# Causal attention with top-2 expert routing, then gated decay layer and feed-forward

A Trainium2 kernel in raw Bass, and a series of changes to it. Each change is traced through the code, then its result is given.

The kernel handles four blocks of 512 tokens: softmax attention over 16 heads in four groups of four, routing to two of eight experts, then a second layer with a decayed state and feed-forward products. For each group the tensor engine projects queries and keys into PSUM, the scalar engine rounds them into `rq` and `rk`, and the vector engine splits them into `QS` and `KS`, whose halves alternate by group. Row scores give the maximum, which is transposed into `QM`; key scores against `QM` are exponentiated into `PT`. Tokens are scattered to expert slots in DRAM by gpsimd, run through the experts with weights loaded by the sync queue, and gathered back. Each engine has one instruction stream, and counting semaphores such as `rs_full`, `rs_free`, `ts_full` and `gathered` order the streams against each other.

## The kernel

This version passes the check below. Parts that the changes do not touch are left out, as marked.

~~~python
from contextlib import ExitStack
import concourse.bass as bass
from concourse import mybir
ALU = mybir.AluOpType
ACT = mybir.ActivationFunctionType
AXX = mybir.AxisListType.X
F32 = mybir.dt.float32
F32R = mybir.dt.float32r
BF16 = mybir.dt.bfloat16
U32 = mybir.dt.uint32
P = 128
NB = 4
TB = 4
SEQ = TB * P
NT = NB * TB
H = 16
DK = P // H
NG = 4
E = 8
TOPK = 2
CAP = int(NB * SEQ * 1.25 / E)
SLOTS = TOPK * CAP
ST = SLOTS // P
HALF = SLOTS // 2
FF = 4
LF = 8
EPS = 1e-5
DUMP = E * SLOTS
NEG = -1e30
NM = 2 * NG
MXU = (0, 1, 3, 5)
OU = (2, 4, 6, 7)
RSU = 1 + 2 * TB
N_CONST = 4 * P + 16 + 2 * NT + 8 + 3
TURN2_AT = 5
COLS = [("ln1_g", 1), ("ln1_b", 1), ("ln2_g", 1), ("ln2_b", 1), ("bq", LF), ("bk", LF), ("bv", LF), ("bg", LF),
        ("decay_logit", LF), ("b1", FF), ("w1_s", FF), ("w2_s", FF), ("h1_s", FF), ("h2_s", FF), ("eb1", E * FF)]
COL = {}
# ... lines 39 to 42 left out
N_COLS = _at
ROWS = ["bo", "b2", "w3_s"] + [f"eb2_{e}" for e in range(E)]
ROW = {n: i for i, n in enumerate(ROWS)}
def TURN(b):
    return b * 3 + 3 if isinstance(b, int) and b == NB - 1 else b * 3 + 4
def VAR(b):
    return b * 4 + 4 if isinstance(b, int) and b == NB - 1 else b * 4 + 6
def build(nc, d):
    ctx = ExitStack()
    with ctx:
        def sb(name, shape, dt=F32):
            return ctx.enter_context(nc.sbuf_tensor(name, shape, dt))
        def sem(name):
            return ctx.enter_context(nc.semaphore(name))
        ps = ctx.enter_context(nc.psum_tensor("ps", [P, 8, 512], F32))
        X = sb("X", [P, NT, P])
# ... lines 59 to 79 left out
        WQS = sb("WQS", [P, H, 4, DK])
        WKS = sb("WKS", [P, H, 4, DK])
        xnT = sb("xnT", [P, NB * SEQ])
        V = sb("V", [P, TB * H, 32])
        rq = sb("rq", [P, SEQ], F32R)
        rk = sb("rk", [P, SEQ], F32R)
        QS = sb("QS", [P, 2, SEQ], F32R)
        KS = sb("KS", [P, 2, SEQ], F32R)
        QM = sb("QM", [P, 2, SEQ], F32R)
        KP = sb("KP", [P, 2, 4, SEQ], F32R)
        mx = sb("mx", [P, TB, 4])
        MX = sb("MX", [P, TB, 4, 32], F32R)
        PT = sb("PT", [P, 4, TB, SEQ])
        rden = sb("rden", [P, TB * 4])
        O = sb("O", [P, TB, P])
        VR = sb("VR", [P, NT, P])
        OG = sb("OG", [P, SEQ])
        OT = sb("OT", [P, SEQ])
        stats = sb("stats", [P, 4, 6])
# ... lines 99 to 115 left out
        pos = sb("pos", [P, 8])
        pos2 = sb("pos2", [P, 8])
        posS = sb("posS", [P, 8], U32)
        posG = sb("posG", [P, 2 * NT], U32)
        dl = sb("dl", [P, TB])
        ex = sb("ex", [P, TB])
        w1t = sb("w1t", [P, TB])
        wts = sb("wts", [P, 2 * NT])
        zero = sb("zero", [P, 10 * P])
        PTflat = PT[:, :, :, :].rearrange("p i j n -> p (i j n)")
        _w, _x = 2 * FF * P, 2 * SLOTS
        W1 = PTflat[:, 0:_w].rearrange("p (s n) -> p s n", s=2)
        W2 = PTflat[:, _w:2 * _w].rearrange("p (s f n) -> p s f n", s=2, f=FF)
        XS = PTflat[:, 2 * _w:2 * _w + _x].rearrange("p (s j n) -> p s j n", s=2, j=ST)
        XST = PTflat[:, 2 * _w + _x:2 * _w + 2 * _x].rearrange("p (s n) -> p s n", s=2)
        HT = sb("HT", [P, 2, FF, SLOTS])
        HTflat = HT[:, :, :, :].rearrange("p s f n -> p (s f n)")
        YS = zero[:, :].rearrange("p (s j n) -> p s j n", s=2, n=P)
        G = HTflat[:, 0:2 * NT * P].rearrange("p (n c) -> p n c", c=P)
        lw = {n: sb("lw_" + n, [P, LF * P]) for n in ("Wq", "Wk", "Wv", "Wg")}
        lwo = sb("lwo", [P, LF, P])
        lw1 = sb("lw1", [P, FF * P])
        lw2 = sb("lw2", [P, FF, P])
        fw1 = sb("fw1", [P, FF * P])
        fw2 = sb("fw2", [P, FF * P])
        fh1 = sb("fh1", [P, FF, FF * P])
        fh2 = sb("fh2", [P, FF, FF * P])
        fw3 = sb("fw3", [P, FF, P])
# ... lines 144 to 147 left out
        aT = sb("aT", [P, SEQ])
        vs = xnT[:, 0:0 + 2 * SEQ].rearrange("p (a n) -> p a n", a=2)
        gs = xnT[:, 2 * SEQ:2 * SEQ + 2 * SEQ].rearrange("p (a n) -> p a n", a=2)
        Vflat = V[:, :, :].rearrange("p n k -> p (n k)")
        kv = OG[:, :]
        st = Vflat[:, 0:0 + 2 * SEQ].rearrange("p (a n) -> p a n", a=2)
        qg = Vflat[:, 2 * SEQ:2 * SEQ + 2 * SEQ].rearrange("p (a n) -> p a n", a=2)
        xp = O[:, :, :]
        aT2 = xn2T[:, :]
        sl = HTflat[:, 2 * NT * P:2 * NT * P + 2 * SEQ].rearrange("p (a n) -> p a n", a=2)
        oT = PT[:, 0:2, :, :].rearrange("p i j n -> p (i j) n")
        hA = PT[:, 2, :, :]
        hB = PT[:, 3, :, :]
        yo = sb("yo", [P, TB, P])
        xs_dram = nc.dram_tensor("xs_dram", [DUMP + TOPK * NB * SEQ, P], F32, kind="Internal").ap()
        ys_dram = nc.dram_tensor("ys_dram", [DUMP, P], F32, kind="Internal").ap()
        x_in = [sem(f"x_in{b}") for b in range(NB)]
        par_in = sem("par_in")
        w0_in = sem("w0_in")
        w1_in = sem("w1_in")
        setup = sem("setup")
        bfc = sem("bfc")
        dve0 = sem("dve0")
        var0, rs0, xn0, tp0, tc0, vp0, vc0 = (sem(n) for n in ("var0", "rs0", "xn0", "tp0", "tc0", "vp0", "vc0"))
        l0 = sem("l0")
        lA = sem("lA")
        rs_full, rs_free = sem("rs_full"), sem("rs_free")
        parts = sem("parts")
        padded = sem("padded")
        mx_done = sem("mx_done")
        m_full, m_done = sem("m_full"), sem("m_done")
        ts_full, exp_done = sem("ts_full"), sem("exp_done")
        pv_done, v_ready = sem("pv_done"), sem("v_ready")
        varA, rsA, xnA = sem("varA"), sem("rsA"), sem("xnA")
        og_done, lT = sem("og_done"), sem("lT")
        e_full, e_done = sem("e_full"), sem("e_done")
        oh_done, dl_done, ex_done, pos_done = sem("oh_done"), sem("dl_done"), sem("ex_done"), sem("pos_done")
        zeroed, scattered = sem("zeroed"), sem("scattered")
        ew_in = [sem(f"ew_in{s}") for s in range(2)]
        xs_in = [sem(f"xs_in{s}") for s in range(2)]
# ... lines 188 to 207 left out
        def tiles(ap):
            return ap.rearrange("p (t n) -> p t n", n=P)
        block = ctx.enter_context(nc.Block())
        @block.sync
        def _(sp):
            x_v = d["x"].rearrange("(b t p) n -> b p t n", t=TB, p=P)
            for b in range(NB):
                sp.dma_start(X[:, b * TB:(b + 1) * TB, :], x_v[b]).then_inc(x_in[b], 16)
                if b == 0:
                    sp.dma_start(const[:, :], d["const"]).then_inc(par_in, 16)
                    sp.dma_start(cols[:, :], d["cols"]).then_inc(par_in, 16)
                    for t, n in ((wq, "WQ"), (wk, "WK"), (wv, "WV"), (wo, "WO"), (wr, "Wr")):
                        sp.dma_start(t[:, :], d[n]).then_inc(w0_in, 16)
            for i, n in enumerate(("bo", "b2", "w3_s")):
                sp.dma_start(rows[:, i, :], d[n].partition_broadcast(P)).then_inc(w1_in, 16)
            for e in range(E):
                sp.dma_start(rows[:, 3 + e, :], d["eb2"][e].partition_broadcast(P)).then_inc(w1_in, 16)
            sp.wait_ge(setup, 3)
            zv = xs_dram[0:DUMP, :].rearrange("(p r) n -> p (r n)", p=P)
            for i in range(4):
                sp.dma_start(zv[:, i * 10 * P:(i + 1) * 10 * P], zero[:, :]).then_inc(zeroed, 16)
            for n in ("Wq", "Wk", "Wv", "Wg"):
                sp.dma_start(lw[n][:, :], d[n]).then_inc(w1_in, 16)
            sp.dma_start(lwo[:, :, :], d["Wo"].rearrange("(f p) n -> p f n", p=P)).then_inc(w1_in, 16)
            for t, n in ((lw1, "W1"), (fw1, "w1_w"), (fw2, "w2_w")):
                sp.dma_start(t[:, :], d[n]).then_inc(w1_in, 16)
            for t, n in ((lw2, "W2"), (fh1, "h1_w"), (fh2, "h2_w"), (fw3, "w3_w")):
                sp.dma_start(t[:, :, :], d[n].rearrange("(f p) n -> p f n", p=P)).then_inc(w1_in, 16)
            with sp.Fori(0, E // 2) as it:
                for s in range(2):
                    x = it * 2 + s
                    sp.wait_ge(pv_done, NB * 2 * NG + 2)
                    sp.wait_ge(y_full, x + 1)
                    sp.dma_start(W1[:, s, :], d["eW1"][bass.ts(x, P), :]).then_inc(ew_in[s], 16)
                    sp.dma_start(W2[:, s, :, :], d["eW2"][bass.ts(x, FF * P), :]
                                 .rearrange("(f p) n -> p f n", p=P)).then_inc(ew_in[s], 16)
                    sp.wait_ge(scattered, 16 * TOPK * NT)
                    sp.wait_ge(xt_full, x + 1)
                    sp.dma_start(XS[:, s, :, :], xs_dram[bass.ts(x, SLOTS), :]
                                 .rearrange("(j p) n -> p j n", p=P)).then_inc(xs_in[s], 16)
            with sp.Fori(0, NB) as b:
                sp.wait_ge(y_out, b + 1)
                sp.dma_start(d["out"][bass.ts(b, SEQ), :].rearrange("(t p) n -> p t n", p=P),
                             yo[:, :, :]).then_inc(out_done, 16)
            sp.wait_ge(out_done, 16 * NB)
        @block.gpsimd
        def _(g):
            g.memset(zero[:, :], 0.0).then_inc(setup, 1)
            g.memset(mhalf[:, :], -0.5).then_inc(setup, 1)
            g.memset(V[:, :, :], 0.0).then_inc(setup, 1)
            g.memset(WQS[:, :, 3:4, :], 0.0).then_inc(setup, 1)
            g.memset(WKS[:, :, 3:4, :], 0.0).then_inc(setup, 1)
            g.memset(onesb[:, :], 1.0).then_inc(setup, 1)
            g.memset(seen[:, TB, :], 0.0).then_inc(setup, 1)
            g.wait_ge(w0_in, 80)
            for c in range(3):
                g.tensor_copy(WQS[:, :, c, :], wq[:, :].rearrange("p (h k) -> p h k", k=DK)).then_inc(setup, 1)
                g.tensor_copy(WKS[:, :, c, :], wk[:, :].rearrange("p (h k) -> p h k", k=DK)).then_inc(setup, 1)
            g.wait_ge(setup, 13)
            g.memset(V[:, :, DK:DK + 1], 1.0).then_inc(setup, 1)
            g.wait_ge(setup, 14)
            def rsqrt(seen_sem, done_sem, value):
                g.wait_ge(seen_sem, value)
                g.tensor_tensor(rstd[:, :], veps[:, :], mhalf[:, :], ALU.pow).then_inc(done_sem, 1)
            for b in range(NB):
                rsqrt(var0, rs0, b + 1)
            def scatter(b):
                g.wait_ge(pos_done, b + 1)
                g.sem_inc(g_paced, 1)
                for t in range(TB):
                    for k in range(TOPK):
                        g.indirect_dma_start(
                            out=xs_dram, out_offset=bass.IndirectOffsetOnAxis(ap=posS[:, 2 * t + k:2 * t + k + 1], axis=0),
                            in_=xn[:, t, :], in_offset=None).then_inc(scattered, 16)
            g.wait_ge(zeroed, 64)
            with g.Fori(0, NB) as b:
                rsqrt(varA, rsA, b + 1)
                scatter(b)
            g.wait_ge(ys_out[0], 16 * E // 2)
            g.wait_ge(ys_out[1], 16 * E // 2)
            def gather(b):
                for i in range(2 * TB):
                    c = b * 2 * TB + i
                    g.indirect_dma_start(
                        out=G[:, c, :], out_offset=None, in_=ys_dram,
                        in_offset=bass.IndirectOffsetOnAxis(ap=posG[:, c:c + 1], axis=0)).then_inc(gathered, 16)
            def gather_end(b):
                g.wait_ge(gathered, 16 * 2 * TB * (b + 1))
                g.sem_inc(rows_here, 1)
            def add_bo(c):
                g.wait_ge(u_in, c + 1)
                g.tensor_tensor(ubo[:, :, :], u[:, :, :],
                                rows[:, ROW["bo"]:ROW["bo"] + 1, :].to_broadcast([P, TB, P]), ALU.add).then_inc(ubo_done, 1)
            def add_b2(c):
                g.wait_ge(rx_in, c + 1)
                g.tensor_tensor(rx[:, :, :], rx[:, :, :],
                                rows[:, ROW["b2"]:ROW["b2"] + 1, :].to_broadcast([P, TB, P]), ALU.add).then_inc(rx_done, 1)
            gather(0)
            gather_end(0)
            rsqrt(varC, rsC, 1)
            rsqrt(varC, rsC, 2)
            add_bo(0)
            gather(1)
            gather_end(1)
            rsqrt(varC, rsC, 3)
            rsqrt(varC, rsC, 4)
            gather(2)
            rsqrt(varC, rsC, 5)
            add_b2(0)
            add_bo(1)
            gather_end(2)
            gather(3)
            gather_end(3)
            def layer1(b, attn, prep):
                rsqrt(varC, rsC, VAR(b))
                if attn:
                    rsqrt(varC, rsC, VAR(b) + 1)
                    add_b2(b + 1)
                if prep:
                    rsqrt(varC, rsC, VAR(b) + 2)
                    rsqrt(varC, rsC, VAR(b) + 3)
                    add_bo(b + 2)
            with g.Fori(0, NB - 2) as b:
                layer1(b, True, True)
            layer1(NB - 2, True, False)
            layer1(NB - 1, False, False)
        @block.scalar
        def _(act):
            act.wait_ge(par_in, 32)
            act.activation(identb[:, :], const[:, 0:P], ACT.Copy).then_inc(bfc, 1)
            act.activation(maskb[:, :], const[:, P:2 * P], ACT.Copy).then_inc(bfc, 1)
            act.activation(maskTb[:, :], const[:, 2 * P:3 * P], ACT.Copy).then_inc(bfc, 1)
            act.activation(trib[:, :], tri_f, ACT.Copy).then_inc(bfc, 1)
            act.activation(decay[:, :], cols[:, COL["decay_logit"]:COL["decay_logit"] + LF], ACT.Sigmoid).then_inc(bfc, 1)
            act.wait_ge(setup, 14)
            for i in range(8):
                ins = act.activation(KP[:, i // 4, i % 4, :], zero[:, 0:SEQ], ACT.Copy)
            ins.then_inc(bfc, 1)
            for b in range(NB):
                act.wait_ge(tp0, b + 1)
                act.activation(xnT[:, b * SEQ:(b + 1) * SEQ], bank[b % 2], ACT.Copy).then_inc(tc0, 1)
                act.wait_ge(vp0, b + 1)
                act.activation(VR[:, b * TB:(b + 1) * TB, :], tiles(bank[2 + b % 2]), ACT.Copy).then_inc(vc0, 1)
            def round_parts(b, g):
                slot = (g * RSU) % 2
                act.wait_ge(rs_full, b * NG * RSU + g * RSU + 1)
                act.activation(rq[:, :], ps[:, 2 * slot, :], ACT.Identity).then_inc(parts, 1)
                act.activation(rk[:, :], ps[:, 2 * slot + 1, :], ACT.Identity, bias=k_one).then_inc(parts, 1)
            def pad(b, g, heads):
                act.wait_ge(rs_free, b * NG * RSU + g * RSU + 3)
                for i in heads:
                    q = slice(32 * i, 32 * i + 32)
                    ins = act.activation(KP[q, g % 2, i, :], KS[q, g % 2, :], ACT.Identity)
                ins.then_inc(padded, 1)
            def gate_exp(tb):
                act.wait_ge(dl_done, tb + 1)
                act.activation(ex[:, :], dl[:, :], ACT.Exp).then_inc(ex_done, 1)
            def store_sums(b, g):
                act.wait_ge(pv_done, b * 2 * NG + 2 * g + 4)
                act.activation(OG[:, :], bank[6], ACT.Identity).then_inc(og_done, 1)
            def attention(b, tail, following):
                act.activation(V[:, :, 0:DK], VR[:, bass.ts(b, TB), :].rearrange("p t (h k) -> p (t h) k", k=DK),
                               ACT.Identity).then_inc(v_ready, 1)
                for g in range(NG):
                    unit = (b, g + 1) if g < NG - 1 else (b + 1, 0) if following else None
                    if unit:
                        round_parts(*unit)
                    for i in range(4):
                        hh = g * 4 + i
                        if i % 2 == 0:
                            act.wait_ge(pv_done, b * 2 * NG + hh // 2 + 1)
                        for j in range(TB):
                            n = hh * TB + j
                            act.wait_ge(ts_full, b * H * TB + n + 1)
                            act.activation(PT[:, i, j, j * P:SEQ], ps[:, 4 + n % 2, 0:SEQ - j * P], ACT.Exp,
                                           scale=float(DK) ** -0.5).then_inc(exp_done, 1)
                        if unit and i < 2:
                            pad(*unit, (2 * i, 2 * i + 1))
                        if g and i == 1:
                            store_sums(b, g - 1)
                    if tail and g == 1:
                        gate_exp(b - 1)
                store_sums(b, NG - 1)
            act.wait_ge(vc0, NB)
            round_parts(0, 0)
            act.wait_ge(bfc, 6)
            pad(0, 0, (0, 1))
            pad(0, 0, (2, 3))
            attention(0, False, True)
            with act.Fori(1, NB - 1) as b:
                attention(b, True, True)
            attention(NB - 1, True, False)
            gate_exp(NB - 1)
            with act.Fori(0, E // 2) as it:
                for s in range(2):
                    x = it * 2 + s
                    for f in range(FF):
                        act.wait_ge(h_full, x * FF + f + 1)
                        act.activation(HT[:, s, f, :].rearrange("p (a n) -> p a n", a=2),
                                       ps[:, 2 * (f % 2):2 * (f % 2) + 2, 0:HALF], ACT.Gelu,
                                       bias=cols[:, bass.ds(x * FF + (COL["eb1"] + f), 1)]).then_inc(h_done, 1)
# ... lines 409 to 411 left out
            def col(name, f=0):
                return cols[:, COL[name] + f:COL[name] + f + 1]
            def turned(n, dst, **kw):
                act.wait_ge(t_full, n)
                act.activation(dst, bank[4], ACT.Identity, **kw).then_inc(t_done, 1)
            def attn_in(n):
                turned(n, aT[:, :], scale=col("ln1_g"), bias=col("ln1_b"))
            def ffn_in(n):
                turned(n, aT2, scale=col("ln2_g"), bias=col("ln2_b"))
            def vg(c, f):
# ... lines 422 to 424 left out
                act.wait_ge(qkvg, c * 4 * LF + 4 * f + 1)
                act.activation(vs[:, f % 2, :], bank[0], ACT.Identity, bias=col("bv", f)).then_inc(v_done, 1)
                act.wait_ge(qkvg, c * 4 * LF + 4 * f + 3)
                act.activation(gs[:, f % 2, :], bank[2], ACT.Sigmoid, bias=col("bg", f)).then_inc(g_done, 1)
            def layer1(b, attn, prep):
                def hidden(n, dst, **kw):
                    act.wait_ge(hid_full, b * 12 + n + 1)
                    act.activation(dst, bank[6 + n % 2], ACT.Gelu, **kw).then_inc(hid_done, 1)
                if attn:
                    vg(b + 1, 0)
                for f in range(FF):
                    hidden(f, hA[:, f, :], bias=col("b1", f))
                if attn:
                    for f in range(1, TURN2_AT):
                        vg(b + 1, f)
                turned(TURN(b), aT2)
                if attn:
                    for f in range(TURN2_AT, LF):
                        vg(b + 1, f)
                for f in range(FF):
                    act.wait_ge(a_full, b * 2 * FF + 2 * f + 1)
                    if f >= 2:
                        act.wait_ge(a_done, b * FF + f - 1)
                    act.activation(sl[:, f % 2, :], bank[f % 2], ACT.Silu, scale=col("w1_s", f)).then_inc(sl_done, 1)
                for f in range(FF):
                    hidden(4 + f, hB[:, f, :], scale=col("h1_s", f))
                if attn:
                    ffn_in(TURN(b) + 1)
                for f in range(FF):
                    hidden(8 + f, hA[:, f, :], scale=col("h2_s", f))
                if prep:
                    attn_in(TURN(b) + 2)
# ... lines 457 to 466 left out
        def _(v):
# ... lines 468 to 476 left out
            class Order:
                def __init__(self, s, n, it):
                    self.s, self.n, self.it, self.k = s, n, it, 0
                def __call__(self, ins):
                    self.k += 1
                    ins.then_inc(self.s, 1)
                    v.wait_ge(self.s, self.it * self.n + self.k)
            def ln_stats(src, link, var_s):
# ... lines 485 to 491 left out
                link(ins)
                v.tensor_scalar(veps[:, :], mv[:, :, 1], EPS, None, ALU.add).then_inc(var_s, 1)
            def ln_apply(src, dst, rs_s, value, done):
                v.wait_ge(rs_s, value)
                for t in range(TB):
                    ins = v.tensor_scalar(dst(t), src(t), mv[:, t, 0:1], rstd[:, t:t + 1], ALU.subtract, ALU.mult)
                ins.then_inc(done, 1)
            def layernorm(src, dst, link, var_s, rs_s, value, done):
                ln_stats(src, link, var_s)
                ln_apply(src, dst, rs_s, value, done)
            o0 = Order(l0, 0, 0)
            for b in range(NB):
                v.wait_ge(x_in[b], 16)
                if b:
                    v.wait_ge(tp0, b)
                layernorm(lambda t: X[:, b * TB + t, :], lambda t: xn[:, t, :], o0, var0, rs0, b + 1, xn0)
            v.wait_ge(setup, 14)
            v.wait_ge(par_in, 32)
            v.memset(MX[:, :, :, :].bitcast(F32), 0.0).then_inc(l0, 1)
            v.wait_ge(l0, 2 * NB + 1)
            NLA = 2 * NG
            NLT = 22
            def make_parts(b, g):
                u0 = g * RSU
                slot = u0 % 2
                v.wait_ge(parts, b * 2 * NG + 2 * g + 2)
                v.scalar_tensor_tensor(out=QS[:, g % 2, :], in0=rq[:, :].bitcast(F32), scalar=q_part,
                                       in1=ps[:, 2 * slot, :], op0=ALU.mult, op1=ALU.add)
                v.scalar_tensor_tensor(out=KS[:, g % 2, :], in0=rk[:, :].bitcast(F32), scalar=k_part,
                                       in1=ps[:, 2 * slot + 1, :], op0=ALU.mult, op1=ALU.add).then_inc(rs_free, 1)
            def row_max(b, g, n):
                t, hp = n // 2, n % 2
                use = g * RSU + 1 + n
                slot = use % 2
                v.wait_ge(rs_full, b * NG * RSU + use + 1)
                v.tensor_reduce(mx[:, t, 2 * hp:2 * hp + 2], ps[:, 2 * slot:2 * slot + 2, 0:(t + 1) * P],
                                AXX, ALU.max).then_inc(rs_free, 1)
            def minus_max(b, g, link):
                v.wait_ge(rs_free, b * NG * RSU + (g + 1) * RSU + 2)
                link(v.tensor_scalar(MX[:, :, :, 24], mx[:, :, :], -1.0, None, ALU.mult))
                v.scalar_tensor_tensor(out=MX[:, :, :, 25], in0=mx[:, :, :], scalar=-1.0,
                                       in1=MX[:, :, :, 24].bitcast(F32), op0=ALU.mult,
                                       op1=ALU.subtract).then_inc(mx_done, 1)
            def add_max(b, g):
                v.wait_ge(m_full, b * NM + MXU[g] + 1)
                v.tensor_tensor(QM[:, g % 2, :], QS[:, g % 2, :].bitcast(F32), tp_bank, ALU.add).then_inc(m_done, 1)
            def attention(b, tail, following):
                link = Order(lA, NLA, b)
                def normalise(g):
                    v.wait_ge(m_full, b * NM + OU[g] + 1)
                    o = tp_bank.rearrange("p (t i k) -> p t i k", t=TB, i=4)
                    rd = rden[:, :].rearrange("p (t i) -> p t i", t=TB)
                    link(v.reciprocal(rd, o[:, :, :, DK]))
                    for t in range(TB):
                        ins = v.tensor_tensor(
                            O[:, t, g * 32:(g + 1) * 32].rearrange("p (i k) -> p i k", k=DK), o[:, t, :, 0:DK],
                            rd[:, t, :].rearrange("p (i a) -> p i a", a=1).to_broadcast([P, 4, DK]), ALU.mult)
                    ins.then_inc(m_done, 1)
                for g in range(NG):
                    minus_max(b, g, link)
                    add_max(b, g)
                    unit = (b, g + 1) if g < NG - 1 else (b + 1, 0) if following else None
                    if unit:
                        make_parts(*unit)
                    for n in range(8):
                        if unit:
                            row_max(*unit, n)
                        if n == 5 and g:
                            normalise(g - 1)
                        if tail and (g, n) in TAIL_AT:
                            tail(TAIL_AT[g, n])
                normalise(NG - 1)
                assert link.k == NLA, link.k
            TAIL_AT = {(0, 1): "turn", (0, 5): "stats", (0, 6): "norm", (1, 1): "turn2", (1, 5): "choose", (2, 1): "place"}
            def tail_of(b):
                link = Order(lT, NLT, b)
                def xt(t):
                    return X[:, bass.ds(b * TB + t, 1), :].rearrange("p a n -> p (a n)")
                def piece(name):
                    parts_of[name]()
                def turn():
                    v.wait_ge(e_full, b * 5 + 1)
                    v.tensor_copy(OT[:, :], tp_bank).then_inc(e_done, 1)
# ... lines 575 to 580 left out
                def norm():
                    v.wait_ge(scattered, b * 16 * TOPK * TB)
                    ln_apply(xt, lambda t: xn[:, t, :], rsA, b + 1, xnA)
                def turn2():
                    v.wait_ge(e_full, b * 5 + 3)
                    v.tensor_copy(xn2T[:, :], tp_bank).then_inc(e_done, 1)
# ... lines 587 to 647 left out
            with v.Fori(0, E // 2) as it:
                for s in range(2):
                    x = it * 2 + s
                    v.wait_ge(xt_full, x + 3)
                    v.tensor_copy(XST[:, s, 0:512], bank[6])
                    v.tensor_copy(XST[:, s, 512:SLOTS], bank[7][:, 0:P]).then_inc(xt_done, 1)
                    v.wait_ge(y_full, x + 3)
                    v.wait_ge(ys_out[s], it * 16)
# ... lines 656 to 658 left out
            def prepare(c, ln, link):
                def tile_x(t):
                    return X[:, bass.ds(c * TB + t, 1), :].rearrange("p a n -> p (a n)")
# ... lines 662 to 670 left out
                def stats1():
                    ln_stats(tile_x, link, varC)
                def apply1(first=isinstance(c, int) and c == 0):
                    if not first:
                        v.wait_ge(ubo_done, c)
                    ln_apply(tile_x, lambda t: u[:, t, :], rsC, ln + 1, u_in)
                def stats2():
                    v.wait_ge(u_in, c + 1)
                    ln_stats(lambda t: u[:, t, :], link, varC)
                def apply2():
                    ln_apply(lambda t: u[:, t, :], lambda t: xp[:, t, :], rsC, ln + 2, lnC)
# ... lines 682 to 706 left out
            def layer1(b, attn, prep, link):
                xb = X[:, bass.ts(b, TB), :]
                def tile_x(t):
                    return X[:, bass.ds(b * TB + t, 1), :].rearrange("p a n -> p (a n)")
                def second():
                    v.wait_ge(row_full, b * 3 + 2)
                    v.wait_ge(rx_done, b + 1)
                    v.tensor_tensor(xb, tiles(bank[5]), rx[:, :, :], ALU.add).then_inc(row_done, 1)
                    v.wait_ge(row_done, b * 3 + 2)
                    ln_stats(tile_x, link, varC)
                def second_apply():
                    ln_apply(tile_x, lambda t: xn[:, t, :], rsC, VAR(b), lnC)
                if attn:
                    attend(b + 1, 0, link)
                    attend(b + 1, 1, link)
                second()
                if attn:
                    attend(b + 1, 2, link)
                second_apply()
                if attn:
                    for f in range(3, LF):
                        attend(b + 1, f, link)
                for f in range(FF):
                    v.wait_ge(a_full, b * 2 * FF + 2 * f + 2)
                    v.wait_ge(sl_done, b * FF + f + 1)
                    v.scalar_tensor_tensor(out=hA[:, f, :], in0=bank[2 + f % 2],
                                           scalar=cols[:, COL["w2_s"] + f:COL["w2_s"] + f + 1],
                                           in1=sl[:, f % 2, :], op0=ALU.mult, op1=ALU.mult).then_inc(a_done, 1)
                if attn:
                    residual(b + 1, b * 3 + 3, VAR(b), link)
                if prep:
                    for piece in prepare(b + 2, VAR(b) + 1, link):
                        piece()
                v.wait_ge(row_full, b * 3 + (4 if attn else 3))
                v.wait_ge(out_done, b * 16)
                v.tensor_tensor(yo[:, :, :], tiles(bank[5]),
                                rows[:, ROW["w3_s"]:ROW["w3_s"] + 1, :].to_broadcast([P, TB, P]),
                                ALU.mult).then_inc(row_done, 1)
                v.wait_ge(row_done, b * 3 + (4 if attn else 3))
                v.tensor_tensor(yo[:, :, :], yo[:, :, :], xb, ALU.add).then_inc(y_out, 1)
            link = Order(lP, 0, 0)
# ... lines 748 to 755 left out
            NLC = LF + 2 + 2 + 2 + 4
# ... lines 757 to 764 left out
        def _(pe):
# ... lines 766 to 772 left out
                    mm = pe.transpose(bank[b % 2][:, t * P:(t + 1) * P], xn[:, t, :], ident)
                mm.then_inc(tp0, 1)
                pe.wait_ge(tc0, b + 1)
                if b >= 2:
                    pe.wait_ge(vc0, b - 1)
                for t in range(TB):
                    c = (b * TB + t) * P
                    mm = pe.matmul(bank[2 + b % 2][:, t * P:(t + 1) * P], xnT[:, c:c + P], wv[:, :], start=True, stop=True)
                mm.then_inc(vp0, 1)
            pe.wait_ge(setup, 14)
            pe.wait_ge(bfc, 4)
            pe.wait_ge(vc0, NB)
            def tail_of(b):
                def piece(name):
                    if name == "turn":
                        for t in range(TB):
                            mm = pe.transpose(tp_bank[:, t * P:(t + 1) * P], O[:, t, :], ident)
                    elif name == "wo":
                        pe.wait_ge(e_done, b * 5 + 1)
                        for t in range(TB):
                            mm = pe.matmul(tp_bank[:, t * P:(t + 1) * P], OT[:, t * P:(t + 1) * P], wo[:, :],
                                           start=True, stop=True)
                    elif name == "turn2":
                        pe.wait_ge(xnA, b + 1)
                        for t in range(TB):
                            mm = pe.transpose(tp_bank[:, t * P:(t + 1) * P], xn[:, t, :], ident)
                    elif name == "logits":
                        pe.wait_ge(e_done, b * 5 + 3)
                        for t in range(TB):
                            mm = pe.matmul(tp_bank[:, t * E:(t + 1) * E], xn2T[:, t * P:(t + 1) * P], wr[:, :],
                                           start=True, stop=True)
                    else:
                        pe.wait_ge(oh_done, b + 1)
                        pe.wait_ge(e_done, b * 5 + 4)
                        for t in range(TB):
                            c = slice(t * 16, (t + 1) * 16)
                            pe.matmul(tp_bank[:, c], trib[:, :], ohb[:, 2 * t:2 * t + 2, :].rearrange("p k e -> p (k e)"),
                                      start=True, stop=False)
                            mm = pe.matmul(tp_bank[:, c], onesb[:, :], seenb[:, t, :], start=False, stop=True)
                    mm.then_inc(e_full, 1)
                return piece
            def slot_of(b, use):
                pe.wait_ge(rs_free, b * NG * RSU + use + 1)
                return use % 2
            def project(b, g):
                s = slot_of(b, g * RSU)
                x = xnT[:, bass.ts(b, SEQ)]
                pe.matmul(ps[:, 2 * s, :], WQS[:, 4 * g:4 * g + 4, :, :].rearrange("p h c k -> p (h c k)"), x,
                          start=True, stop=True)
                pe.matmul(ps[:, 2 * s + 1, :], WKS[:, 4 * g:4 * g + 4, :, :].rearrange("p h c k -> p (h c k)"), x,
                          start=True, stop=True).then_inc(rs_full, 1)
            def row_scores(b, g, n):
                t, hp = n // 2, n % 2
                s = slot_of(b, g * RSU + 1 + n)
                if n == 0:
                    pe.wait_ge(rs_free, b * NG * RSU + g * RSU + 3)
                if n == 4:
                    pe.wait_ge(padded, (b * NG + g) * 2 + 2)
                for a in range(2):
                    i = 2 * hp + a
                    if n < 4:
                        pe.matmul(ps[:, 2 * s + a, 0:(t + 1) * P], QS[32 * i:32 * i + 32, g % 2, t * P:(t + 1) * P],
                                  KS[32 * i:32 * i + 32, g % 2, 0:(t + 1) * P], start=True, stop=False)
                    else:
                        pe.matmul(ps[:, 2 * s + a, 0:(t + 1) * P], QS[:, g % 2, t * P:(t + 1) * P],
                                  KP[:, g % 2, i, 0:(t + 1) * P], start=True, stop=False)
                    mm = pe.matmul(ps[:, 2 * s + a, t * P:(t + 1) * P], identb[:, :], maskb[:, :],
                                   start=False, stop=True)
                mm.then_inc(rs_full, 1)
            def attention(b, tail, following):
                def claim(m, e):
                    pe.wait_ge(m_done, b * NM + m)
                    if tail:
                        pe.wait_ge(e_done, (b - 1) * 5 + e)
                def turn_max(g):
                    claim(MXU[g], (0, 2, 4, 5)[g])
                    pe.wait_ge(mx_done, b * NG + g + 1)
                    for t in range(TB):
                        mm = pe.transpose(tp_bank[:, t * P:(t + 1) * P],
                                          MX[:, t, :, :].rearrange("p i c -> p (i c)").bitcast(F32), ident)
                    mm.then_inc(m_full, 1)
                def key_scores(g, i, js):
                    for j in js:
                        n = (g * 4 + i) * TB + j
                        pe.wait_ge(exp_done, b * H * TB + n + 1)
                        pe.matmul(ps[:, 4 + n % 2, 0:SEQ - j * P], KP[:, g % 2, i, j * P:(j + 1) * P],
                                  QM[:, g % 2, j * P:SEQ], start=True, stop=False)
                        pe.matmul(ps[:, 4 + n % 2, 0:P], identb[:, :], maskTb[:, :],
                                  start=False, stop=True).then_inc(ts_full, 1)
                def values(g, p, js):
                    if 0 in js:
                        pe.wait_ge(exp_done, b * H * TB + (4 * g + 2 * p + 2) * TB + 2)
                        if p == 0:
                            pe.wait_ge(v_ready, b + 1)
                            pe.wait_ge(og_done, b * NG + g)
                    for j in js:
                        for i in (2 * p, 2 * p + 1):
                            mm = pe.matmul(bank[6][32 * i:32 * i + 32, j * P:SEQ], V[:, j * H + g * 4 + i, :],
                                           PT[:, i, j, j * P:SEQ], start=(j == 0), stop=(j == TB - 1),
                                           skip_group_check=True)
                    if TB - 1 in js:
                        mm.then_inc(pv_done, 1)
                def turn_out(g):
                    claim(OU[g], (3, 5, 5, 5)[g])
                    pe.wait_ge(og_done, b * NG + g + 1)
                    for t in range(TB):
                        mm = pe.transpose(tp_bank[:, t * P:(t + 1) * P], OG[:, t * P:(t + 1) * P], ident)
                    mm.then_inc(m_full, 1)
# ... lines 881 to 958 left out
            def project1(c, f):
                for m, (n, done) in enumerate((("Wv", v_done), ("Wk", k_done), ("Wg", g_done), ("Wq", q_done))):
                    pe.wait_ge(done, c * LF + f)
                    pe.matmul(bank[m], lw[n][:, f * P:(f + 1) * P], aT[:, :], start=True, stop=True).then_inc(qkvg, 1)
            def layer1(b, attn, prep):
                def hidden(n, products):
                    pe.wait_ge(hid_done, b * 12 + n)
                    for i, (w, x) in enumerate(products):
                        mm = pe.matmul(bank[6 + n % 2], w, x, start=(i == 0), stop=(i == len(products) - 1))
                    mm.then_inc(hid_full, 1)
                if attn:
                    pe.wait_ge(t_done, TURN(b) - 1)
                    project1(b + 1, 0)
                for f in range(FF):
                    hidden(f, [(lw1[:, f * P:(f + 1) * P], aT2)])
                if attn:
                    project1(b + 1, 1)
                pe.wait_ge(hid_done, b * 12 + 5)
                to_rows(b * 3 + 2, hA, lw2, FF)
                if attn:
                    for f in range(2, TURN2_AT):
                        project1(b + 1, f)
                turn(TURN(b), xn)
                if attn:
                    for f in range(TURN2_AT, LF):
                        project1(b + 1, f)
                pe.wait_ge(t_done, TURN(b))
                for f in range(FF):
                    if f >= 2:
                        pe.wait_ge(sl_done, b * FF + f - 1)
                        pe.wait_ge(a_done, b * FF + f - 1)
                    elif attn:
                        pe.wait_ge((v_done, k_done)[f], (b + 2) * LF)
                        pe.wait_ge((g_done, q_done)[f], (b + 2) * LF)
                    pe.matmul(bank[f % 2], fw1[:, f * P:(f + 1) * P], aT2, start=True, stop=True).then_inc(a_full, 1)
                    pe.matmul(bank[2 + f % 2], fw2[:, f * P:(f + 1) * P], aT2, start=True, stop=True).then_inc(a_full, 1)
                if attn:
                    pe.wait_ge(o_ready, (b + 2) * LF)
                    to_rows(b * 3 + 3, oT, lwo, LF)
                pe.wait_ge(a_done, b * FF + FF)
                for f in range(FF):
                    hidden(4 + f, [(fh1[:, c, f * P:(f + 1) * P], hA[:, c, :]) for c in range(FF)])
                if attn:
                    turn(TURN(b) + 1, xn)
                pe.wait_ge(hid_done, b * 12 + 9)
                for f in range(FF):
                    hidden(8 + f, [(fh2[:, c, f * P:(f + 1) * P], hB[:, c, :]) for c in range(FF)])
                if prep:
                    turn(TURN(b) + 2, xp)
                pe.wait_ge(hid_done, b * 12 + 13)
                to_rows(b * 3 + (4 if attn else 3), hA, fw3, FF)
# ... lines 1010 to 1047 left out
def kernel(**inputs):
# ... lines 1049 to 1071 left out
    d = {k[3:]: nc.dram_tensor(k, v.shape, mybir.dt.from_np(v.dtype), kind="ExternalInput").ap() for k, v in arrays.items()}
    d["out"] = nc.dram_tensor("out_dram", (NT * P, P), F32, kind="ExternalOutput").ap()
# ... lines 1074 to 1077 left out
~~~

## The check

Each version is built for the chip and then run in the instruction-level simulator with its race detector on. The run must end, and the outputs must be finite and agree with the reference within bounds. A version can fail by a data race (a PSUM bank conflict among them), a semaphore race, a deadlock, NaN or inf, wrong values, a read of memory that it has not written, or a refusal by the build. The simulator fills memory that was never written with NaN and refuses most reads of bytes that still belong to an earlier tile.

## Change 1, to the kernel above

~~~diff
--- before.py
+++ after.py
@@ -826,16 +826,10 @@
                 s = slot_of(b, g * RSU + 1 + n)
                 if n == 0:
                     pe.wait_ge(rs_free, b * NG * RSU + g * RSU + 3)
-                if n == 4:
-                    pe.wait_ge(padded, (b * NG + g) * 2 + 2)
                 for a in range(2):
                     i = 2 * hp + a
-                    if n < 4:
-                        pe.matmul(ps[:, 2 * s + a, 0:(t + 1) * P], QS[32 * i:32 * i + 32, g % 2, t * P:(t + 1) * P],
-                                  KS[32 * i:32 * i + 32, g % 2, 0:(t + 1) * P], start=True, stop=False)
-                    else:
-                        pe.matmul(ps[:, 2 * s + a, 0:(t + 1) * P], QS[:, g % 2, t * P:(t + 1) * P],
-                                  KP[:, g % 2, i, 0:(t + 1) * P], start=True, stop=False)
+                    pe.matmul(ps[:, 2 * s + a, 0:(t + 1) * P], QS[32 * i:32 * i + 32, g % 2, t * P:(t + 1) * P],
+                              KS[32 * i:32 * i + 32, g % 2, 0:(t + 1) * P], start=True, stop=False)
                     mm = pe.matmul(ps[:, 2 * s + a, t * P:(t + 1) * P], identb[:, :], maskb[:, :],
                                    start=False, stop=True)
                 mm.then_inc(rs_full, 1)
@@ -855,8 +849,8 @@
                     for j in js:
                         n = (g * 4 + i) * TB + j
                         pe.wait_ge(exp_done, b * H * TB + n + 1)
-                        pe.matmul(ps[:, 4 + n % 2, 0:SEQ - j * P], KP[:, g % 2, i, j * P:(j + 1) * P],
-                                  QM[:, g % 2, j * P:SEQ], start=True, stop=False)
+                        pe.matmul(ps[:, 4 + n % 2, 0:SEQ - j * P], KS[32 * i:32 * i + 32, g % 2, j * P:(j + 1) * P],
+                                  QM[32 * i:32 * i + 32, g % 2, j * P:SEQ], start=True, stop=False)
                         pe.matmul(ps[:, 4 + n % 2, 0:P], identb[:, :], maskTb[:, :],
                                   start=False, stop=True).then_inc(ts_full, 1)
                 def values(g, p, js):
~~~

The change makes `row_scores` and `key_scores` contract over 32-partition slices of `QS`, `KS` and `QM` throughout, and drops the wait on `padded` and the reads of `KP`. Two things are to be checked: whether `make_parts` rewrites a half of `KS` only after `key_scores` has read it, and whether the 32 rows of head `i` in `KS` and `QM` hold every term of its scores.

`make_parts` writes `KS[:, g % 2, :]`, so group g's half is next written two units later, behind `v.wait_ge(parts, b * 2 * NG + 2 * g + 2)`. The scalar engine raises `parts` for that unit in `round_parts`, at the head of the pass after g. Pass g itself waits on `ts_full` sixteen times, up to 64b + 16(g + 1). Each count comes from the mask matmul behind a `KS` matmul, and the Trainium skill's page "TensorE: Matmul & The Clock Gate" says matmuls complete in program order. All sixteen reads precede the rewrite. `row_scores` reads end sooner, since `row_max` awaits each on the vector queue, and `pad` reads `KS` earlier on the scalar queue that raises `parts`.

`pad` fills `KP[q, g % 2, i, :]` only for rows 32i to 32i + 31, over a `KP` copied from `zero`. The other 96 rows multiplied `QM` by 0. Each head owns 4 × 8 = 32 rows, and `MX` columns 24 and 25 of those 32 carry the negated maximum. The slices keep every nonzero term, and `row_scores` at n = 0 still waits on `rs_free` for the split.

Verdict: it passes the check.

Result: the version passed the check.

## Change 2, on top of change 1

~~~diff
--- before.py
+++ after.py
@@ -86,7 +86,6 @@
         QS = sb("QS", [P, 2, SEQ], F32R)
         KS = sb("KS", [P, 2, SEQ], F32R)
         QM = sb("QM", [P, 2, SEQ], F32R)
-        KP = sb("KP", [P, 2, 4, SEQ], F32R)
         mx = sb("mx", [P, TB, 4])
         MX = sb("MX", [P, TB, 4, 32], F32R)
         PT = sb("PT", [P, 4, TB, SEQ])
@@ -122,16 +121,13 @@
         w1t = sb("w1t", [P, TB])
         wts = sb("wts", [P, 2 * NT])
         zero = sb("zero", [P, 10 * P])
-        PTflat = PT[:, :, :, :].rearrange("p i j n -> p (i j n)")
-        _w, _x = 2 * FF * P, 2 * SLOTS
-        W1 = PTflat[:, 0:_w].rearrange("p (s n) -> p s n", s=2)
-        W2 = PTflat[:, _w:2 * _w].rearrange("p (s f n) -> p s f n", s=2, f=FF)
-        XS = PTflat[:, 2 * _w:2 * _w + _x].rearrange("p (s j n) -> p s j n", s=2, j=ST)
-        XST = PTflat[:, 2 * _w + _x:2 * _w + 2 * _x].rearrange("p (s n) -> p s n", s=2)
+        W1 = sb("W1", [P, 2, FF * P])
+        W2 = sb("W2", [P, 2, FF, P])
+        XS = sb("XS", [P, 2, ST, P])
+        XST = sb("XST", [P, 2, SLOTS])
         HT = sb("HT", [P, 2, FF, SLOTS])
-        HTflat = HT[:, :, :, :].rearrange("p s f n -> p (s f n)")
         YS = zero[:, :].rearrange("p (s j n) -> p s j n", s=2, n=P)
-        G = HTflat[:, 0:2 * NT * P].rearrange("p (n c) -> p n c", c=P)
+        G = HT[:, :, :, :].rearrange("p s f n -> p (s f n)")[:, 0:2 * NT * P].rearrange("p (n c) -> p n c", c=P)
         lw = {n: sb("lw_" + n, [P, LF * P]) for n in ("Wq", "Wk", "Wv", "Wg")}
         lwo = sb("lwo", [P, LF, P])
         lw1 = sb("lw1", [P, FF * P])
@@ -154,7 +150,7 @@
         qg = Vflat[:, 2 * SEQ:2 * SEQ + 2 * SEQ].rearrange("p (a n) -> p a n", a=2)
         xp = O[:, :, :]
         aT2 = xn2T[:, :]
-        sl = HTflat[:, 2 * NT * P:2 * NT * P + 2 * SEQ].rearrange("p (a n) -> p a n", a=2)
+        sl = XST[:, :, 0:SEQ]
         oT = PT[:, 0:2, :, :].rearrange("p i j n -> p (i j) n")
         hA = PT[:, 2, :, :]
         hB = PT[:, 3, :, :]
@@ -173,7 +169,6 @@
         lA = sem("lA")
         rs_full, rs_free = sem("rs_full"), sem("rs_free")
         parts = sem("parts")
-        padded = sem("padded")
         mx_done = sem("mx_done")
         m_full, m_done = sem("m_full"), sem("m_done")
         ts_full, exp_done = sem("ts_full"), sem("exp_done")
@@ -236,7 +231,6 @@
             with sp.Fori(0, E // 2) as it:
                 for s in range(2):
                     x = it * 2 + s
-                    sp.wait_ge(pv_done, NB * 2 * NG + 2)
                     sp.wait_ge(y_full, x + 1)
                     sp.dma_start(W1[:, s, :], d["eW1"][bass.ts(x, P), :]).then_inc(ew_in[s], 16)
                     sp.dma_start(W2[:, s, :, :], d["eW2"][bass.ts(x, FF * P), :]
@@ -271,7 +265,9 @@
                 g.tensor_tensor(rstd[:, :], veps[:, :], mhalf[:, :], ALU.pow).then_inc(done_sem, 1)
             for b in range(NB):
                 rsqrt(var0, rs0, b + 1)
-            def scatter(b):
+            g.wait_ge(zeroed, 64)
+            with g.Fori(0, NB) as b:
+                rsqrt(varA, rsA, b + 1)
                 g.wait_ge(pos_done, b + 1)
                 g.sem_inc(g_paced, 1)
                 for t in range(TB):
@@ -279,10 +275,6 @@
                         g.indirect_dma_start(
                             out=xs_dram, out_offset=bass.IndirectOffsetOnAxis(ap=posS[:, 2 * t + k:2 * t + k + 1], axis=0),
                             in_=xn[:, t, :], in_offset=None).then_inc(scattered, 16)
-            g.wait_ge(zeroed, 64)
-            with g.Fori(0, NB) as b:
-                rsqrt(varA, rsA, b + 1)
-                scatter(b)
             g.wait_ge(ys_out[0], 16 * E // 2)
             g.wait_ge(ys_out[1], 16 * E // 2)
             def gather(b):
@@ -340,9 +332,6 @@
             act.activation(trib[:, :], tri_f, ACT.Copy).then_inc(bfc, 1)
             act.activation(decay[:, :], cols[:, COL["decay_logit"]:COL["decay_logit"] + LF], ACT.Sigmoid).then_inc(bfc, 1)
             act.wait_ge(setup, 14)
-            for i in range(8):
-                ins = act.activation(KP[:, i // 4, i % 4, :], zero[:, 0:SEQ], ACT.Copy)
-            ins.then_inc(bfc, 1)
             for b in range(NB):
                 act.wait_ge(tp0, b + 1)
                 act.activation(xnT[:, b * SEQ:(b + 1) * SEQ], bank[b % 2], ACT.Copy).then_inc(tc0, 1)
@@ -353,12 +342,6 @@
                 act.wait_ge(rs_full, b * NG * RSU + g * RSU + 1)
                 act.activation(rq[:, :], ps[:, 2 * slot, :], ACT.Identity).then_inc(parts, 1)
                 act.activation(rk[:, :], ps[:, 2 * slot + 1, :], ACT.Identity, bias=k_one).then_inc(parts, 1)
-            def pad(b, g, heads):
-                act.wait_ge(rs_free, b * NG * RSU + g * RSU + 3)
-                for i in heads:
-                    q = slice(32 * i, 32 * i + 32)
-                    ins = act.activation(KP[q, g % 2, i, :], KS[q, g % 2, :], ACT.Identity)
-                ins.then_inc(padded, 1)
             def gate_exp(tb):
                 act.wait_ge(dl_done, tb + 1)
                 act.activation(ex[:, :], dl[:, :], ACT.Exp).then_inc(ex_done, 1)
@@ -381,8 +364,6 @@
                             act.wait_ge(ts_full, b * H * TB + n + 1)
                             act.activation(PT[:, i, j, j * P:SEQ], ps[:, 4 + n % 2, 0:SEQ - j * P], ACT.Exp,
                                            scale=float(DK) ** -0.5).then_inc(exp_done, 1)
-                        if unit and i < 2:
-                            pad(*unit, (2 * i, 2 * i + 1))
                         if g and i == 1:
                             store_sums(b, g - 1)
                     if tail and g == 1:
@@ -390,9 +371,6 @@
                 store_sums(b, NG - 1)
             act.wait_ge(vc0, NB)
             round_parts(0, 0)
-            act.wait_ge(bfc, 6)
-            pad(0, 0, (0, 1))
-            pad(0, 0, (2, 3))
             attention(0, False, True)
             with act.Fori(1, NB - 1) as b:
                 attention(b, True, True)
~~~

The change removes `KP`, `pad` and `padded`, gives `W1`, `W2`, `XS` and `XST` their own buffers, places `sl` in `XST`, drops a `pv_done` wait, and inlines `scatter`. Two things are to be checked: whether `round_parts` rewrites `rq` and `rk` only after `make_parts` has read them, and whether `sl` is written only after the last expert's reads of `XST`.

`round_parts(b, g + 1)` overwrites `rq` and `rk` after `rs_full` reaches 36b + 9(g + 1) + 1. `project` of that unit supplies the count, and its `slot_of` first waits for `rs_free` at 36b + 9g + 10. `make_parts(b, g)`, the reader, raises `rs_free` to 36b + 9g + 3, the count `row_scores` awaits at n = 0 before using the split. The overwrite stands seven increments behind the read, with no help needed from `pad`.

`sl` is `XST[:, :, 0:SEQ]`, written by the Silu in `layer1`, which the scalar queue issues after the expert `Fori`. That loop waits on `h_full` for each expert and f, ending at 7 × 4 + 3 + 1 = 32, before the Gelu takes the last hidden product over 640 slots. Those products are the reads of `XST`, so they are finished when the Silu writes.

`W1`, `W2`, `XS` and `XST` no longer lie in `PT`, so the weight loads overwrite no attention data and need no `pv_done`. The inlined `scatter` keeps its lines in order.

Verdict: it passes the check.

Result: the version passed the check.

## Change 3, on top of change 1

~~~diff
--- before.py
+++ after.py
@@ -265,24 +265,52 @@
                 g.tensor_copy(WKS[:, :, c, :], wk[:, :].rearrange("p (h k) -> p h k", k=DK)).then_inc(setup, 1)
             g.wait_ge(setup, 13)
             g.memset(V[:, :, DK:DK + 1], 1.0).then_inc(setup, 1)
-            g.wait_ge(setup, 14)
+            for i in range(8):
+                ins = g.tensor_copy(KP[:, i // 4, i % 4, :], zero[:, 0:SEQ])
+            ins.then_inc(setup, 1)
+            g.wait_ge(setup, 15)
             def rsqrt(seen_sem, done_sem, value):
                 g.wait_ge(seen_sem, value)
                 g.tensor_tensor(rstd[:, :], veps[:, :], mhalf[:, :], ALU.pow).then_inc(done_sem, 1)
             for b in range(NB):
                 rsqrt(var0, rs0, b + 1)
-            def scatter(b):
+            def pad(b, grp):
+                g.wait_ge(rs_free, b * NG * RSU + grp * RSU + 3)
+                if not (isinstance(b, int) and b == 0 and grp == 0):
+                    g.wait_ge(ts_full, b * H * TB + (grp - 1) * 4 * TB)
+                g.sem_inc(g_paced, 1)
+                for i in range(4):
+                    q = slice(32 * i, 32 * i + 32)
+                    ins = g.tensor_copy(KP[q, grp % 2, i, :], KS[q, grp % 2, :])
+                ins.then_inc(padded, 1)
+            def scatter(b, pads):
                 g.wait_ge(pos_done, b + 1)
+                g.wait_ge(padded, pads)
                 g.sem_inc(g_paced, 1)
                 for t in range(TB):
                     for k in range(TOPK):
                         g.indirect_dma_start(
                             out=xs_dram, out_offset=bass.IndirectOffsetOnAxis(ap=posS[:, 2 * t + k:2 * t + k + 1], axis=0),
                             in_=xn[:, t, :], in_offset=None).then_inc(scattered, 16)
+            def attention(b, tail, following):
+                pad(b, 1)
+                if tail:
+                    rsqrt(varA, rsA, b)
+                pad(b, 2)
+                pad(b, 3)
+                if tail:
+                    scatter(b - 1, b * NG + NG)
+                    g.wait_ge(scattered, b * 16 * TOPK * TB)
+                if following:
+                    pad(b + 1, 0)
+            pad(0, 0)
+            attention(0, False, True)
             g.wait_ge(zeroed, 64)
-            with g.Fori(0, NB) as b:
-                rsqrt(varA, rsA, b + 1)
-                scatter(b)
+            with g.Fori(1, NB - 1) as b:
+                attention(b, True, True)
+            attention(NB - 1, True, False)
+            rsqrt(varA, rsA, NB)
+            scatter(NB - 1, NB * NG)
             g.wait_ge(ys_out[0], 16 * E // 2)
             g.wait_ge(ys_out[1], 16 * E // 2)
             def gather(b):
@@ -339,10 +367,7 @@
             act.activation(maskTb[:, :], const[:, 2 * P:3 * P], ACT.Copy).then_inc(bfc, 1)
             act.activation(trib[:, :], tri_f, ACT.Copy).then_inc(bfc, 1)
             act.activation(decay[:, :], cols[:, COL["decay_logit"]:COL["decay_logit"] + LF], ACT.Sigmoid).then_inc(bfc, 1)
-            act.wait_ge(setup, 14)
-            for i in range(8):
-                ins = act.activation(KP[:, i // 4, i % 4, :], zero[:, 0:SEQ], ACT.Copy)
-            ins.then_inc(bfc, 1)
+            act.wait_ge(setup, 15)
             for b in range(NB):
                 act.wait_ge(tp0, b + 1)
                 act.activation(xnT[:, b * SEQ:(b + 1) * SEQ], bank[b % 2], ACT.Copy).then_inc(tc0, 1)
@@ -353,12 +378,6 @@
                 act.wait_ge(rs_full, b * NG * RSU + g * RSU + 1)
                 act.activation(rq[:, :], ps[:, 2 * slot, :], ACT.Identity).then_inc(parts, 1)
                 act.activation(rk[:, :], ps[:, 2 * slot + 1, :], ACT.Identity, bias=k_one).then_inc(parts, 1)
-            def pad(b, g, heads):
-                act.wait_ge(rs_free, b * NG * RSU + g * RSU + 3)
-                for i in heads:
-                    q = slice(32 * i, 32 * i + 32)
-                    ins = act.activation(KP[q, g % 2, i, :], KS[q, g % 2, :], ACT.Identity)
-                ins.then_inc(padded, 1)
             def gate_exp(tb):
                 act.wait_ge(dl_done, tb + 1)
                 act.activation(ex[:, :], dl[:, :], ACT.Exp).then_inc(ex_done, 1)
@@ -369,9 +388,10 @@
                 act.activation(V[:, :, 0:DK], VR[:, bass.ts(b, TB), :].rearrange("p t (h k) -> p (t h) k", k=DK),
                                ACT.Identity).then_inc(v_ready, 1)
                 for g in range(NG):
-                    unit = (b, g + 1) if g < NG - 1 else (b + 1, 0) if following else None
-                    if unit:
-                        round_parts(*unit)
+                    if g < NG - 1:
+                        round_parts(b, g + 1)
+                    elif following:
+                        round_parts(b + 1, 0)
                     for i in range(4):
                         hh = g * 4 + i
                         if i % 2 == 0:
@@ -381,8 +401,6 @@
                             act.wait_ge(ts_full, b * H * TB + n + 1)
                             act.activation(PT[:, i, j, j * P:SEQ], ps[:, 4 + n % 2, 0:SEQ - j * P], ACT.Exp,
                                            scale=float(DK) ** -0.5).then_inc(exp_done, 1)
-                        if unit and i < 2:
-                            pad(*unit, (2 * i, 2 * i + 1))
                         if g and i == 1:
                             store_sums(b, g - 1)
                     if tail and g == 1:
@@ -390,9 +408,6 @@
                 store_sums(b, NG - 1)
             act.wait_ge(vc0, NB)
             round_parts(0, 0)
-            act.wait_ge(bfc, 6)
-            pad(0, 0, (0, 1))
-            pad(0, 0, (2, 3))
             attention(0, False, True)
             with act.Fori(1, NB - 1) as b:
                 attention(b, True, True)
@@ -505,7 +520,7 @@
                 if b:
                     v.wait_ge(tp0, b)
                 layernorm(lambda t: X[:, b * TB + t, :], lambda t: xn[:, t, :], o0, var0, rs0, b + 1, xn0)
-            v.wait_ge(setup, 14)
+            v.wait_ge(setup, 15)
             v.wait_ge(par_in, 32)
             v.memset(MX[:, :, :, :].bitcast(F32), 0.0).then_inc(l0, 1)
             v.wait_ge(l0, 2 * NB + 1)
@@ -779,7 +794,7 @@
                     c = (b * TB + t) * P
                     mm = pe.matmul(bank[2 + b % 2][:, t * P:(t + 1) * P], xnT[:, c:c + P], wv[:, :], start=True, stop=True)
                 mm.then_inc(vp0, 1)
-            pe.wait_ge(setup, 14)
+            pe.wait_ge(setup, 15)
             pe.wait_ge(bfc, 4)
             pe.wait_ge(vc0, NB)
             def tail_of(b):
~~~

The change moves the zeroing of `KP` and the `pad` copies from the scalar engine to gpsimd, interleaves them there with `rsqrt` and `scatter`, and raises the `setup` waits to 15. Two things are to be checked: whether every wait in gpsimd's new order can be met, and whether `make_parts` rewrites a half of `KS` only after `pad` has read it.

`setup` collects seven memsets, six copies, the ones of `V` and the last `KP` copy: 15. `pad(b, grp)` waits for its unit's `make_parts` and for `ts_full` at 64b + 16(grp - 1), tiles the scalar engine awaits before rounding that unit. `rsqrt(varA, rsA, b)` follows `pad(b, 1)`, and "stats" falls in pass 0; `scatter` follows `pad(b, 3)`, and "place" falls in pass 2. Its `padded` target, 4b + 4, equals the pads already issued. These waits can be met.

`pad(0, 0)` reads half 0 of `KS`, starting with rows 0 to 31. `make_parts(0, 2)` rewrites that half once `parts` reaches 6. That count follows `project`, paced by the vector engine's `rs_free`, and group 0's exponentials, fed by `key_scores` on `KS`. `row_scores` does not await `padded`; gpsimd's own `scatter` does. The chain to the rewrite passes through none of gpsimd's `pad` copies, so the vector engine can write `KS` while the first copy reads it.

Only `KP` could be torn, and neither score function reads it, so a chip's outputs would be unharmed; the access is still an unordered read and write.

Verdict: it fails with a data race.

Result: the version failed with a data race.

~~~text
RaceCondition: Single-core race (core 0)
WRITE(KS) without proper synchronization with prior op READ(KS) which is Pool instruction #32, but this WRITE is only synchronized with Pool instructions through #31.
Prior Instruction I-209 :  PL TensorCopy out=[dt.float32r@KP_set:[[4096, 32], [1, 512]]] in=[dt.float32r@KS_set:[[1024, 32], [1, 512]]] 
Current Instruction I-1900 : DVE TensorScalarPtr out=[dt.float32r@KS_set:[[1024, 128], [1, 512]]] in=[dt.float32@rk_set:[[512, 128], [1, 512]], dt.float32@const_set+569:[[571, 128], [1, 1]], dt.float32@ps_set+512:[[4096, 128], [1, 512]]] op0=AluOpType.mult reverse0=False op1=AluOpType.add reverse1=False apply_transpose=False is_tensor_scalar_addr=False is_scalar_tensor_tensor=True is_tensor_tensor_scan=False negate_second_output=False  update:S[rs_free]++1
  Fi
~~~

## Change 4, on top of change 2

~~~diff
--- before.py
+++ after.py
@@ -304,11 +304,11 @@
             rsqrt(varC, rsC, 3)
             rsqrt(varC, rsC, 4)
             gather(2)
+            gather(3)
             rsqrt(varC, rsC, 5)
             add_b2(0)
             add_bo(1)
             gather_end(2)
-            gather(3)
             gather_end(3)
             def layer1(b, attn, prep):
                 rsqrt(varC, rsC, VAR(b))
@@ -352,9 +352,10 @@
                 act.activation(V[:, :, 0:DK], VR[:, bass.ts(b, TB), :].rearrange("p t (h k) -> p (t h) k", k=DK),
                                ACT.Identity).then_inc(v_ready, 1)
                 for g in range(NG):
-                    unit = (b, g + 1) if g < NG - 1 else (b + 1, 0) if following else None
-                    if unit:
-                        round_parts(*unit)
+                    if g < NG - 1:
+                        round_parts(b, g + 1)
+                    elif following:
+                        round_parts(b + 1, 0)
                     for i in range(4):
                         hh = g * 4 + i
                         if i % 2 == 0:
~~~

The change issues `gather(3)` right after `gather(2)`, ahead of `gather_end(2)`, and replaces `unit` in the scalar engine's `attention` with an if/elif. Two things are to be checked: whether the `gathered` count awaited in `gather_end(2)` is reached only once all rows of `gather(2)` have landed, and whether `round_parts` is called for the same units as before.

`gather(b)` issues 2 × 4 = 8 indirect DMAs with `.then_inc(gathered, 16)`, adding 128. `gather_end(1)` holds gpsimd until 256, and only then is `gather(2)` issued. With `gather(3)` directly behind it, sixteen DMAs are in flight and can carry the count to 512. `gather_end(2)` waits for 16 × 8 × 3 = 384. The `rsqrt`, `add_b2(0)` and `add_bo(1)` in between wait on `varC`, `rx_in` and `u_in`, none of which counts gathered rows.

The Trainium skill's page "DMA: Bandwidth & Descriptors" says that for GpSimd-issued DMAs all 16 engines post their own +1 and finish independently. So 120 increments from `gather(2)` and 8 from `gather(3)` also make 384, with rows of `gather(2)` still missing.

In the scalar engine, g = 0, 1, 2 call `round_parts(b, g + 1)`, and g = 3 calls `round_parts(b + 1, 0)` only if `following`. The tuple gave the same units, so that part holds.

`g.sem_inc(rows_here, 1)` can therefore announce block 2's rows of `G` before they have landed.

Verdict: it fails with a semaphore race.

Result: the version failed with a semaphore race.

~~~text
SemaphoreRace: Pool (I-354) waits for semaphore $154 gathered >= 384, which can be met by Pool (I-301) (incremented it to 272), Pool (I-304) (incremented it to 288), Pool (I-307) (incremented it to 304), Pool (I-310) (incremented it to 320), Pool (I-313) (incremented it to 336), Pool (I-316) (incremented it to 352), Pool (I-319) (incremented it to 368), Pool (I-322) (incremented it to 384) and also by Pool (I-325) (incremented it to 400), Pool (I-328) (incremented it to 416), Pool (I-331) (incremented it to 432), Pool (I-334) (incremented it to 448), Pool (I-337) (incremented it to 464), Pool (I-340) (incremented it to 480), Pool (I-343) (incremented it to 496), Pool (I-346) (incremented it to 512): on hardware the wait may pass after either.
~~~

## Change 5, to the kernel above

~~~diff
--- before.py
+++ after.py
@@ -265,24 +265,52 @@
                 g.tensor_copy(WKS[:, :, c, :], wk[:, :].rearrange("p (h k) -> p h k", k=DK)).then_inc(setup, 1)
             g.wait_ge(setup, 13)
             g.memset(V[:, :, DK:DK + 1], 1.0).then_inc(setup, 1)
-            g.wait_ge(setup, 14)
+            for i in range(8):
+                ins = g.tensor_copy(KP[:, i // 4, i % 4, :], zero[:, 0:SEQ])
+            ins.then_inc(setup, 1)
+            g.wait_ge(setup, 15)
             def rsqrt(seen_sem, done_sem, value):
                 g.wait_ge(seen_sem, value)
                 g.tensor_tensor(rstd[:, :], veps[:, :], mhalf[:, :], ALU.pow).then_inc(done_sem, 1)
             for b in range(NB):
                 rsqrt(var0, rs0, b + 1)
-            def scatter(b):
+            def pad(b, grp):
+                g.wait_ge(rs_free, b * NG * RSU + grp * RSU + 3)
+                if not (isinstance(b, int) and b == 0 and grp == 0):
+                    g.wait_ge(ts_full, b * H * TB + (grp - 1) * 4 * TB)
+                g.sem_inc(g_paced, 1)
+                for i in range(4):
+                    q = slice(32 * i, 32 * i + 32)
+                    ins = g.tensor_copy(KP[q, grp % 2, i, :], KS[q, grp % 2, :])
+                ins.then_inc(padded, 1)
+            def scatter(b, pads):
                 g.wait_ge(pos_done, b + 1)
+                g.wait_ge(padded, pads)
                 g.sem_inc(g_paced, 1)
                 for t in range(TB):
                     for k in range(TOPK):
                         g.indirect_dma_start(
                             out=xs_dram, out_offset=bass.IndirectOffsetOnAxis(ap=posS[:, 2 * t + k:2 * t + k + 1], axis=0),
                             in_=xn[:, t, :], in_offset=None).then_inc(scattered, 16)
+            def attention(b, tail, following):
+                pad(b, 1)
+                if tail:
+                    rsqrt(varA, rsA, b)
+                pad(b, 2)
+                pad(b, 3)
+                if tail:
+                    scatter(b - 1, b * NG + NG)
+                    g.wait_ge(scattered, b * 16 * TOPK * TB)
+                if following:
+                    pad(b + 1, 0)
+            pad(0, 0)
+            attention(0, False, True)
             g.wait_ge(zeroed, 64)
-            with g.Fori(0, NB) as b:
-                rsqrt(varA, rsA, b + 1)
-                scatter(b)
+            with g.Fori(1, NB - 1) as b:
+                attention(b, True, True)
+            attention(NB - 1, True, False)
+            rsqrt(varA, rsA, NB)
+            scatter(NB - 1, NB * NG)
             g.wait_ge(ys_out[0], 16 * E // 2)
             g.wait_ge(ys_out[1], 16 * E // 2)
             def gather(b):
@@ -339,10 +367,7 @@
             act.activation(maskTb[:, :], const[:, 2 * P:3 * P], ACT.Copy).then_inc(bfc, 1)
             act.activation(trib[:, :], tri_f, ACT.Copy).then_inc(bfc, 1)
             act.activation(decay[:, :], cols[:, COL["decay_logit"]:COL["decay_logit"] + LF], ACT.Sigmoid).then_inc(bfc, 1)
-            act.wait_ge(setup, 14)
-            for i in range(8):
-                ins = act.activation(KP[:, i // 4, i % 4, :], zero[:, 0:SEQ], ACT.Copy)
-            ins.then_inc(bfc, 1)
+            act.wait_ge(setup, 15)
             for b in range(NB):
                 act.wait_ge(tp0, b + 1)
                 act.activation(xnT[:, b * SEQ:(b + 1) * SEQ], bank[b % 2], ACT.Copy).then_inc(tc0, 1)
@@ -353,12 +378,6 @@
                 act.wait_ge(rs_full, b * NG * RSU + g * RSU + 1)
                 act.activation(rq[:, :], ps[:, 2 * slot, :], ACT.Identity).then_inc(parts, 1)
                 act.activation(rk[:, :], ps[:, 2 * slot + 1, :], ACT.Identity, bias=k_one).then_inc(parts, 1)
-            def pad(b, g, heads):
-                act.wait_ge(rs_free, b * NG * RSU + g * RSU + 3)
-                for i in heads:
-                    q = slice(32 * i, 32 * i + 32)
-                    ins = act.activation(KP[q, g % 2, i, :], KS[q, g % 2, :], ACT.Identity)
-                ins.then_inc(padded, 1)
             def gate_exp(tb):
                 act.wait_ge(dl_done, tb + 1)
                 act.activation(ex[:, :], dl[:, :], ACT.Exp).then_inc(ex_done, 1)
@@ -369,9 +388,10 @@
                 act.activation(V[:, :, 0:DK], VR[:, bass.ts(b, TB), :].rearrange("p t (h k) -> p (t h) k", k=DK),
                                ACT.Identity).then_inc(v_ready, 1)
                 for g in range(NG):
-                    unit = (b, g + 1) if g < NG - 1 else (b + 1, 0) if following else None
-                    if unit:
-                        round_parts(*unit)
+                    if g < NG - 1:
+                        round_parts(b, g + 1)
+                    elif following:
+                        round_parts(b + 1, 0)
                     for i in range(4):
                         hh = g * 4 + i
                         if i % 2 == 0:
@@ -381,8 +401,6 @@
                             act.wait_ge(ts_full, b * H * TB + n + 1)
                             act.activation(PT[:, i, j, j * P:SEQ], ps[:, 4 + n % 2, 0:SEQ - j * P], ACT.Exp,
                                            scale=float(DK) ** -0.5).then_inc(exp_done, 1)
-                        if unit and i < 2:
-                            pad(*unit, (2 * i, 2 * i + 1))
                         if g and i == 1:
                             store_sums(b, g - 1)
                     if tail and g == 1:
@@ -390,9 +408,6 @@
                 store_sums(b, NG - 1)
             act.wait_ge(vc0, NB)
             round_parts(0, 0)
-            act.wait_ge(bfc, 6)
-            pad(0, 0, (0, 1))
-            pad(0, 0, (2, 3))
             attention(0, False, True)
             with act.Fori(1, NB - 1) as b:
                 attention(b, True, True)
@@ -505,7 +520,7 @@
                 if b:
                     v.wait_ge(tp0, b)
                 layernorm(lambda t: X[:, b * TB + t, :], lambda t: xn[:, t, :], o0, var0, rs0, b + 1, xn0)
-            v.wait_ge(setup, 14)
+            v.wait_ge(setup, 15)
             v.wait_ge(par_in, 32)
             v.memset(MX[:, :, :, :].bitcast(F32), 0.0).then_inc(l0, 1)
             v.wait_ge(l0, 2 * NB + 1)
@@ -826,11 +841,11 @@
                 s = slot_of(b, g * RSU + 1 + n)
                 if n == 0:
                     pe.wait_ge(rs_free, b * NG * RSU + g * RSU + 3)
-                if n == 4:
-                    pe.wait_ge(padded, (b * NG + g) * 2 + 2)
+                if n == 2:
+                    pe.wait_ge(padded, b * NG + g + 1)
                 for a in range(2):
                     i = 2 * hp + a
-                    if n < 4:
+                    if n < 2:
                         pe.matmul(ps[:, 2 * s + a, 0:(t + 1) * P], QS[32 * i:32 * i + 32, g % 2, t * P:(t + 1) * P],
                                   KS[32 * i:32 * i + 32, g % 2, 0:(t + 1) * P], start=True, stop=False)
                     else:
~~~

The change moves the zeroing of `KP` and the `pad` copies to gpsimd, interleaved with `rsqrt` and `scatter`, and makes `row_scores` read `KP` from `n == 2`. Two things are to be checked: whether `pad` rewrites a half of `KP` only after `row_scores` and `key_scores` have read it, and whether gpsimd's order and the `padded` waits form no cycle.

`pad(b, grp)` writes half `grp % 2`, last filled two units earlier. It waits for `ts_full` at 64b + 16(grp - 1), which with 16 tiles a group covers `key_scores` through that earlier unit, also across blocks when grp is 0 or 1. The mask matmul raising `ts_full` follows the `KP` matmul, and matmuls complete in order. Its `rs_free` wait, 36b + 9grp + 3, is its own `make_parts`, which the vector queue issues after the earlier unit's eight `row_max`, each behind a `row_scores` count. Both readers are done. The half of `KS` that `pad` reads is rewritten two units later on the vector queue, behind `row_max` at n = 2, whose `row_scores` awaited that pad's `padded` count, so the copies are done too.

`row_scores` at n = 2 awaits `padded` at 4b + g + 1, the count of `pad(b, g)`. That pad itself waits for `make_parts(b, g)` and tiles two units old, which the scalar engine awaits before rounding the unit. `rsqrt(varA, rsA, b)` follows `pad(b, 1)`, enough for pass 0, where "stats" falls. `scatter` follows `pad(b, 3)`, and "place" falls in pass 2; its target 4b + 4 is already issued. No circle closes. `pe.wait_ge(setup, 14)` suffices, since `KP` reads stand behind `padded`.

Verdict: it passes the check.

Result: the version passed the check.
